# A change to a kernel

A Trainium2 kernel in Tile for eight cores. Each change is traced through the code before it is run; then its result is given, and at the end why.

## The inputs

From the reference program:

~~~python
kernel_name = 'mk_prb_d1_jaxref_r8_e1c778'
~~~

The reference program's inputs, by name, type and shape, before any split over the cores:

~~~text
L0_attn_x: bfloat16 [1, 1024, 256]
L0_attn_Wq: bfloat16 [256, 256]
L0_attn_Wk: bfloat16 [256, 256]
L0_attn_Wv: bfloat16 [256, 256]
L0_attn_Wg: bfloat16 [256, 16]
L0_attn_bg: bfloat16 [16]
L0_attn_Wo: bfloat16 [256, 256]
L0_attn_bo: bfloat16 [256]
L0_ffn_W_q: bfloat16 [256, 128]
L0_ffn_keys: bfloat16 [2, 64, 64]
L0_ffn_down_embed: bfloat16 [512, 256]
L0_ffn_up_embed: bfloat16 [512, 256]
L0_ffn_gate_w: bfloat16 [256, 1024]
L0_ffn_up_w: bfloat16 [256, 1024]
L0_ffn_down_w: bfloat16 [1024, 256]
~~~

## The kernel

This version passes the check below.

~~~python
import numpy as np
import ml_dtypes
from concourse import bass, mybir
from concourse.libnrt import get_dma_mask_from_physical, logical_to_physical_core_id
BF = mybir.dt.bfloat16
F32 = mybir.dt.float32
ALU = mybir.AluOpType
ACTF = mybir.ActivationFunctionType
def input_shard_spec():
    return {"L0_attn_x": (None, ("core_a", "core_b", "hbm"), None)}
def _consts():
    p = np.arange(128)
    ident = np.eye(128, dtype=np.float32)
    mask = (p[:, None] <= p[None, :]).astype(np.float32)
    sel = (p[:, None] % 16 == p[None, :] % 16).astype(np.float32)
    bm = (p[:, None] // 16 == np.arange(16)[None, :] % 8).astype(np.float32)
    cb = np.concatenate([ident, mask, sel, bm], axis=1).astype(ml_dtypes.bfloat16)
    t = np.arange(1024)
    inv = 1.0 / 10000.0 ** (np.arange(8, dtype=np.float64) / 8.0)
    fr = t[:, None] * inv[None, :]
    c, s = np.cos(fr), np.sin(fr)
    pc = np.zeros((1024, 33), np.float32)
    pc[:, 0:8] = c
    pc[:, 8:16] = c
    pc[:, 16:24] = s
    pc[:, 24:32] = -s
    ms = np.zeros((64, 128), np.float32)
    for core in range(8):
        src = p // 16
        pc[core * 128:(core + 1) * 128, 32] = np.where(src < core, 0.0, -1e4)
        c2 = np.arange(8)
        ms[core * 8:core * 8 + 8] = (src[None, :] <= c2[:, None]) & (c2[:, None] < core)
    return cb, pc, ms
def kernel(tc, ins, outs):
    nc = tc.nc
    out = outs[0]
    x = ins["L0_attn_x"][0]
    cb_np, pc_np, ms_np = _consts()
    cb_d = nc.inline_tensor(cb_np, name="cb_d")
    pc_d = nc.inline_tensor(pc_np, name="pc_d")
    ms_d = nc.inline_tensor(ms_np, name="ms_d")
    V = nc.vector
    A = nc.scalar
    Po = nc.gpsimd
    mm = nc.tensor.matmul
    SY = mybir.DependencyInfo(mybir.DependencyClass.Sync, mybir.DependencyReason.DATA)
    NS = mybir.DependencyInfo(mybir.DependencyClass.NoSync, mybir.DependencyReason.DATA)
    with tc.sbuf_pool(name="sb", bufs=1) as sb, tc.psum_pool(name="ps", bufs=1) as ps:
        def T(name, shape, dt=BF):
            return sb.tile(shape, dt, name=name)
        def P(tag, shape, dt, bufs, name):
            return ps.tile(shape, dt, tag=tag, bufs=bufs, name=name)
        Lall = T("Lall", [8, 16], F32)
        R = T("R", [128, 272])
        qall = T("qall", [128, 8, 128])
        every = T("every", [128, 8, 256])
        cb = T("cb", [128, 400])
        mbias = T("mbias", [128, 128])
        U = T("U", [128, 128], F32)
        epsc = T("epsc", [128, 1], F32)
        onec = T("onec", [128, 1], F32)
        mone = T("mone", [128, 1], F32)
        pc = T("pc", [128, 33], F32)
        ms = T("ms", [8, 128], F32)
        tabb = T("tabb", [128, 32])
        xB = T("xB", [128, 256])
        W1 = T("W1", [128, 2, 784])
        brow = T("brow", [1, 272])
        Wr = T("Wr", [128, 2, 128])
        kk = T("kk", [128, 2, 64])
        de = T("de", [128, 4, 256])
        ue = T("ue", [128, 4, 256])
        gw = T("gw", [128, 2, 1024])
        uw = T("uw", [128, 2, 1024])
        dw = T("dw", [128, 8, 256])
        Wo = T("Wo", [128, 2, 256])
        warm = T("warm", [128, 512])
        ident, mask, sel, bm = cb[:, 0:128], cb[:, 128:256], cb[:, 256:384], cb[:, 384:400]
        ones_row = cb[0:1, 128:256]
        ld = nc.sync.dma_start
        la = nc.scalar.dma_start
        lg = nc.gpsimd.dma_start
        tr = nc.tensor.transpose
        r2 = lambda w: w.rearrange("(k p) n -> p k n", p=128)
        row = lambda w: w.rearrange("(o n) -> o n", o=1)
        cc_ctx = tc.collective(replica_groups=[list(range(8))], shared_outs=[Lall[:], R[:], qall[:], every[:]], sems=4)
        with cc_ctx as cc:
         with tc.manual_schedule():
            ld(out=xB[:], in_=x)
            ld(out=cb[:], in_=cb_d[:])
            la(out=de[:], in_=r2(ins["L0_ffn_down_embed"]))
            ld(out=W1[:, :, 0:256], in_=r2(ins["L0_attn_Wk"]))
            la(out=W1[:, :, 528:784], in_=r2(ins["L0_attn_Wq"]))
            nc.scalar.preload_act_table_set("natural_log_exp_and_others")
            ld(out=W1[:, :, 272:528], in_=r2(ins["L0_attn_Wv"]))
            ld(out=brow[:, 0:16], in_=row(ins["L0_attn_bg"]))
            pid = nc.sync.partition_id()
            ld(out=pc[:], in_=pc_d[bass.ds(pid * 128, 128), :])
            ld(out=ms[:], in_=ms_d[bass.ds(pid * 8, 8), :])
            ld(out=ue[:], in_=r2(ins["L0_ffn_up_embed"]))
            gwv, uwv, dwv = (r2(ins["L0_ffn_" + n]) for n in ("gate_w", "up_w", "down_w"))
            ld(out=gw[:, :, 0:512], in_=gwv[:, :, 0:512])
            lg(out=W1[:, :, 256:272], in_=r2(ins["L0_attn_Wg"]))
            lg(out=Wr[:], in_=r2(ins["L0_ffn_W_q"]))
            lg(out=kk[0:64, :, :], in_=ins["L0_ffn_keys"].rearrange("t d k -> d t k"))
            lg(out=kk[64:128, :, :], in_=ins["L0_ffn_keys"].rearrange("t d k -> d t k"))
            lg(out=brow[:, 16:272], in_=row(ins["L0_attn_bo"]))
            pq = T("pq", [128, 272])
            pk = T("pk", [128, 272])
            Z = T("Z", [128, 2, 64, 2])
            V.memset(warm[:], 0.0)
            V.memset(epsc[:], 1e-5)
            V.memset(onec[:], 1.0)
            V.memset(pq[:, 256:272], 0.0)
            V.memset(pk[:, 256:272], 0.0)
            V.memset(Z[:], 0.0)
            dpid = nc.vector.partition_id()
            wps = P("acc", [128, 512], F32, 1, "wps")
            def dummy(n, w=512):
                for _ in range(n):
                    mm(wps[:, 0:w], lhsT=warm[:, 0:128], rhs=warm[:, 0:w], start=True, stop=True)
            dummy(6)
            Po.tensor_copy(U[:], mask)
            Po.tensor_scalar(mbias[:], mask, -1.0, 1e30, ALU.add, ALU.mult)
            st = T("st", [128, 6], F32)
            mv = T("mv", [128, 2], F32)
            lv = T("lv", [128, 1], F32)
            rs = T("rs", [128, 1], F32)
            xn = T("xn", [128, 256])
            V.bn_stats(st[:], xB[:])
            V.bn_aggr(mv[:], st[:])
            A.activation(lv[:], mv[:, 1:2], ACTF.Ln, bias=epsc[:], scale=1.0)
            A.activation(rs[:], lv[:], ACTF.Exp, scale=-0.5)
            dT0 = P("sc", [128, 512], BF, 4, "dT0")
            dT1 = P("sc", [128, 512], BF, 4, "dT1")
            deT = T("deT", [128, 2, 512])
            for k, d_ in enumerate((dT0, dT1)):
                for e in range(4):
                    tr(d_[:, 128 * e:128 * e + 128], de[:, e, 128 * k:128 * k + 128], ident)
            V.tensor_scalar(xn[:], xB[:], mv[:, 0:1], rs[:], ALU.subtract, ALU.mult)
            A.copy(deT[:, 0], dT0[:])
            A.copy(deT[:, 1], dT1[:])
            xT_ps = P("m", [128, 2, 128], BF, 3, "xTp")
            xT = T("xT", [128, 2, 128])
            for k in range(2):
                tr(xT_ps[:, k, :], xn[:, 128 * k:128 * k + 128], ident)
            V.tensor_copy(xT[:], xT_ps[:])
            kg = P("sc", [128, 272], F32, 4, "kg")
            vq = P("sc", [128, 512], F32, 4, "vq")
            qr_ps = P("m", [128, 128], F32, 3, "qrp")
            for k in range(2):
                mm(kg[:], lhsT=xT[:, k, :], rhs=W1[:, k, 0:272], start=(k == 0), stop=False)
            mm(kg[:, 256:272], lhsT=ones_row, rhs=brow[:, 0:16], start=False, stop=True)
            for k in range(2):
                mm(vq[:], lhsT=xT[:, k, :], rhs=W1[:, k, 272:784], start=(k == 0), stop=(k == 1))
            for k in range(2):
                mm(qr_ps[:], lhsT=Wr[:, k, :], rhs=xT[:, k, :], start=(k == 0), stop=(k == 1))
            eg = T("eg", [128, 16], F32)
            lnb = T("lnb", [128, 16], F32)
            G = T("G", [128, 16], F32)
            Lm = T("Lm", [1, 16], F32)
            qb = T("qb", [128, 256])
            qm = T("qm", [128, 128])
            v1 = T("v1", [128, 16, 17])
            hb = lambda a, n: a.unsqueeze(2).broadcast_to([128, 16, n])
            def rope_tiles(nm):
                return (T(nm + "t2", [128, 2, 16, 16]), T(nm + "r", [128, 256]), T(nm + "r1", [128, 256]),
                        T(nm + "E", [128, 256]))
            def rope_mul(eng, t2, src, tab):
                s4 = src.rearrange("p (h d) -> p h d", d=16).unsqueeze(1).broadcast_to([128, 2, 16, 16])
                tb = tab.rearrange("p (a d) -> p a d", a=2).unsqueeze(2).broadcast_to([128, 2, 16, 16])
                eng.tensor_tensor(t2[:], s4, tb, ALU.mult)
            def rope_add(eng, t2, r):
                t1 = t2[:, 1].rearrange("p h (a d) -> p h a d", a=2)
                r4 = r[:].rearrange("p (h a d) -> p h a d", a=2, d=8)
                t0 = t2[:, 0].rearrange("p h (a d) -> p h a d", a=2)
                eng.tensor_tensor(r4, t0, t1[:, :, ::-1, :], ALU.add)
            kt2, kr, kr1, kE = rope_tiles("k")
            qt2, qr, qr1, qE = rope_tiles("q")
            Po.tensor_copy(tabb[:], pc[:, 0:32])
            A.activation(eg[:], kg[:, 256:272], ACTF.Exp, scale=-1.0)
            V.tensor_scalar(eg[:], eg[:], 0.25, 1.0 / 0.9995 - 1.0, ALU.min, ALU.max)
            A.activation(lnb[:], eg[:], ACTF.Ln, bias=1.0)
            rope_mul(V, kt2, kg[:, 0:256], pc[:, 0:32])
            dps = P("m", [128, 32], F32, 3, "dps")
            mm(dps[:, 0:16], lhsT=U[:], rhs=lnb[:], start=True, stop=True)
            mm(dps[0:1, 16:32], lhsT=onec[:], rhs=lnb[:], start=True, stop=True, skip_group_check=True)
            A.copy(qb[:], vq[:, 256:512])
            qm_i = A.copy(qm[:], qr_ps[:])
            A.activation(G[:], dps[:, 0:16], ACTF.Exp)
            rope_add(V, kt2, kr)
            A.activation(kE[:], kr[:], ACTF.Exp)
            A.copy(Lm[:], dps[0:1, 16:32])
            for t_, v_, c0 in ((gw, gwv, 512), (uw, uwv, 0), (uw, uwv, 512)):
                i_ = ld(out=t_[:, :, c0:c0 + 512], in_=v_[:, :, c0:c0 + 512])
                tc.add_manual_dep(i_.ins, qm_i.ins.name, SY, reason="pace loads")
            incQ = cc.remote_dma_broadcast_einops(qall[:], qm[:], remote_sem=cc.sems[3], repeat="R p f -> S p R f")
            incL = cc.remote_dma_broadcast_einops(Lall[:], Lm[:], remote_sem=cc.sems[0], repeat="R p f -> S (R p) f")
            rope_mul(Po, qt2, qb[:], tabb[:])
            V.tensor_scalar(kr1[:], kr[:], 1.0, None, ALU.add)
            V.tensor_tensor(v1[:, :, 0:16], vq[:, 0:256].rearrange("p (h d) -> p h d", d=16), hb(G[:], 16), ALU.mult)
            V.scalar_tensor_tensor(pk[:, 0:256], kE[:], 1.0, kr1[:], ALU.min, ALU.max)
            V.tensor_copy(v1[:, :, 16], G[:])
            dummy(4)
            sl = P("m", [16, 272], F32, 3, "sl")
            for h in range(16):
                mm(sl[:, 17 * h:17 * h + 17], lhsT=pk[:, 16 * h:16 * h + 16], rhs=v1[:, h, :], start=True, stop=True,
                   skip_group_check=True)
            tk_ps = P("m", [128, 4, 128], BF, 3, "tkp")
            for a in range(4):
                c0 = 128 * (a // 2) + 16 * (a % 2)
                tr(tk_ps[:, a, :], pk[:, c0:c0 + 128], ident)
            slb = T("slb", [16, 272])
            rope_add(V, qt2, qr)
            V.tensor_scalar(qr1[:], qr[:], 1.0, None, ALU.add)
            A.activation(qE[:], qr[:], ACTF.Exp)
            sl_i = A.copy(slb[:], sl[:])
            for t_, v_ in ((Wo[:], r2(ins["L0_attn_Wo"])), (dw[:, 0:4], dwv[:, 0:4]), (dw[:, 4:8], dwv[:, 4:8])):
                i_ = ld(out=t_, in_=v_)
                tc.add_manual_dep(i_.ins, sl_i.ins.name, SY, reason="pace loads")
            incR = cc.remote_dma_broadcast_einops(R[:], slb[:], remote_sem=cc.sems[1], repeat="R p f -> S (R p) f")
            cc.wait_inc(cc.sems[3], incQ, acquire=[qall[:]])
            qv = qall[:].rearrange("p (s r) f -> p s (r f)", s=2)
            for hf in range(2):
                sl_ = slice(64 * hf, 64 * hf + 64)
                V.tensor_copy(Z[sl_, :, :, hf], qv[sl_, :, bass.ds(dpid * 64, 64)])
            V.scalar_tensor_tensor(pq[:, 0:256], qE[:], 1.0, qr1[:], ALU.min, ALU.max)
            kT = T("kT", [128, 4, 128])
            qT = T("qT", [128, 4, 128])
            A.copy(kT[:], tk_ps[:])
            r_ps = P("m", [128, 2, 64], F32, 3, "rps")
            for s in range(2):
                mm(r_ps[:, s, :], lhsT=Z[:, s].rearrange("p m f -> p (m f)"), rhs=kk[:, s, :], start=True, stop=True,
                   skip_group_check=True)
            rr = T("rr", [128, 2, 64], F32)
            scs = [P("sc", [128, 4, 128], F32, 4, f"sc{i}") for i in range(4)]
            for i in range(2, 4):
                mm(scs[i][:], lhsT=ident, rhs=mbias[:].unsqueeze(1).broadcast_to([128, 4, 128]), start=True, stop=False,
                   skip_group_check=True)
            tq_ps = P("m", [128, 4, 128], BF, 3, "tqp")
            for a in range(4):
                c0 = 128 * (a // 2) + 16 * (a % 2)
                tr(tq_ps[:, a, :], pq[:, c0:c0 + 128], ident)
            V.tensor_copy(qT[:], tq_ps[:])
            A.copy(rr[:], r_ps[:])
            S = T("S", [128, 8, 64], F32)
            Po.tensor_tensor(S[:], rr[:, 0, 0:8].unsqueeze(2).broadcast_to([128, 8, 64]),
                             rr[:, 1].unsqueeze(1).broadcast_to([128, 8, 64]), ALU.add)
            m8 = T("m8", [128, 2, 8], F32)
            all8 = T("all8", [128, 8, 8], F32)
            top = T("top", [128, 8], F32)
            ns0 = T("ns0", [128, 1], F32)
            ez = T("ez", [128, 8], F32)
            Zs = T("Zs", [128, 1], F32)
            nlz = T("nlz", [128, 1], F32)
            for s in range(2):
                V.max(m8[:, s, :], rr[:, s, :])
            V.tensor_tensor(all8[:], m8[:, 0].unsqueeze(2).broadcast_to([128, 8, 8]),
                            m8[:, 1].unsqueeze(1).broadcast_to([128, 8, 8]), ALU.add)
            Pm = T("Pm", [128, 16, 128])
            Pv = Pm[:].rearrange("p (i h) t -> p i h t", i=4)
            for a in range(4):
                for i in range(4):
                    mm(scs[i][:, a, :], lhsT=kT[32 * i:32 * i + 16, a, :], rhs=qT[32 * i:32 * i + 16, a, :],
                       start=(i < 2), stop=True, tile_position=(32 * i, 0), skip_group_check=True)
            cc.wait_inc(cc.sems[0], incL, acquire=[Lall[:]])
            fps = P("m", [128, 16], F32, 3, "fps")
            mm(fps[:], lhsT=ms[:], rhs=Lall[:], start=True, stop=True)
            Fm = T("Fm", [128, 16], F32)
            A.activation(Fm[:], fps[:], ACTF.Exp, bias=pc[:, 32:33], scale=-1.0)
            cc.wait_inc(cc.sems[1], incR, acquire=[R[:]])
            FR = T("FR", [128, 16, 17])
            V.tensor_tensor(FR[:], R[:].rearrange("p (h e) -> p h e", e=17), hb(Fm[:], 17), ALU.mult)
            sps = P("m", [128, 16, 17], F32, 3, "sps")
            mm(sps[:], lhsT=sel, rhs=FR[:], start=True, stop=True)
            for i in (2, 3):
                A.activation(Pv[:, i], scs[i][:], ACTF.Relu)
            V.tensor_tensor(Pv[:, 0], scs[0][:], mask.unsqueeze(1).broadcast_to([128, 4, 128]), ALU.mult)
            SinM = T("SinM", [128, 16, 17])
            V.tensor_tensor(SinM[:], sps[:], hb(bm, 17), ALU.mult)
            V.tensor_tensor(Pv[:, 1], scs[1][:], mask.unsqueeze(1).broadcast_to([128, 4, 128]), ALU.mult)
            V.max(top[:], all8[:].rearrange("p a b -> p (a b)"))
            V.tensor_scalar(ns0[:], top[:, 0:1], -1.0, None, ALU.mult)
            A.activation(ez[:], top[:], ACTF.Exp, bias=ns0[:], accum_out=Zs[:])
            A.activation(nlz[:], Zs[:], ACTF.Ln)
            V.tensor_tensor(nlz[:], ns0[:], nlz[:], ALU.subtract)
            ES = T("ES", [128, 512], F32)
            Sf = S[:].rearrange("p a b -> p (a b)")
            A.activation(ES[:], Sf, ACTF.Exp, bias=nlz[:])
            num = P("m", [128, 272], F32, 3, "num")
            first = True
            for i in (2, 0, 3, 1):
                for a in range(4):
                    h = 8 * (a // 2) + 2 * i + (a % 2)
                    mm(num[:, 17 * h:17 * h + 17], lhsT=Pv[:, i, a, :], rhs=v1[:, h, :], start=first, stop=False,
                       skip_group_check=True)
                    first = False
            for j in range(2):
                mm(num[:, 136 * j:136 * j + 136], lhsT=qT[:, 2 * j, :], rhs=SinM[:, 8 * j:8 * j + 8, :], start=False,
                   stop=True, skip_group_check=True)
            g_ps = P("sc", [128, 4, 128], F32, 4, "gps")
            for e in range(4):
                for k in range(2):
                    mm(g_ps[:, e, :], lhsT=deT[:, k, 128 * e:128 * e + 128], rhs=xT[:, k, :], start=(k == 0),
                       stop=(k == 1), skip_group_check=True)
            hT = T("hT", [128, 8, 128])
            sg = T("sg", [128, 8, 128])
            def mlp_in(w, half, nm):
                t_ = P("sc", [128, 4, 128], F32, 4, nm)
                for c in range(4):
                    i0 = 128 * (4 * half + c)
                    for k in range(2):
                        mm(t_[:, c, :], lhsT=w[:, k, i0:i0 + 128], rhs=xT[:, k, :], start=(k == 0), stop=(k == 1),
                           skip_group_check=True)
                return t_
            gp0 = mlp_in(gw, 0, "gp0")
            up0 = mlp_in(uw, 0, "up0")
            gp1 = mlp_in(gw, 1, "gp1")
            nv = num[:].rearrange("p (h e) -> p h e", e=17)
            den = T("den", [128, 16], F32)
            rec = T("rec", [128, 16], F32)
            y = T("y", [128, 256])
            V.scalar_tensor_tensor(den[:], G[:], 1e-6, nv[:, :, 16], ALU.mult, ALU.add)
            V.reciprocal(rec[:], den[:])
            V.tensor_tensor(y[:].rearrange("p (h d) -> p h d", d=16), nv[:, :, 0:16], hb(rec[:], 16), ALU.mult)
            yps = P("m", [128, 2, 128], BF, 3, "yps")
            yT = T("yT", [128, 2, 128])
            for k in range(2):
                tr(yps[:, k, :], y[:, 128 * k:128 * k + 128], ident)
            gs = T("gs", [128, 4, 128])
            A.activation(gs[:], g_ps[:], ACTF.Silu)
            W = T("W", [128, 512])
            sw = T("sw", [128, 1], F32)
            V.scalar_tensor_tensor(W[:], Sf, top[:, 7:8], ES[:], ALU.is_ge, ALU.mult, accum_out=sw[:])
            V.tensor_copy(yT[:], yps[:])
            V.tensor_scalar(sw[:], sw[:], -1.0, 1.0, ALU.mult, ALU.add)
            V.tensor_tensor(W[:, 511:512], W[:, 511:512], sw[:], ALU.add)
            up1 = mlp_in(uw, 1, "up1")
            wT_ps = P("m", [128, 4, 128], BF, 3, "wTp")
            for e in range(4):
                tr(wT_ps[:, e, :], W[:, 128 * e:128 * e + 128], ident)
            A.activation(sg[:, 0:4], gp0[:], ACTF.Silu)
            A.activation(sg[:, 4:8], gp1[:], ACTF.Silu)
            HT = T("HT", [128, 4, 128])
            V.tensor_tensor(hT[:, 0:4], sg[:, 0:4], up0[:], ALU.mult)
            V.tensor_tensor(HT[:], gs[:], wT_ps[:], ALU.mult)
            V.tensor_tensor(hT[:, 4:8], sg[:, 4:8], up1[:], ALU.mult)
            acc = P("acc", [128, 256], F32, 1, "acc")
            mm(acc[:], lhsT=ident, rhs=xB[:], start=True, stop=False)
            mm(acc[:], lhsT=ones_row, rhs=brow[:, 16:272], start=False, stop=False)
            for k in range(2):
                mm(acc[:], lhsT=yT[:, k, :], rhs=Wo[:, k, :], start=False, stop=False)
            for c in range(4):
                mm(acc[:], lhsT=hT[:, c, :], rhs=dw[:, c, :], start=False, stop=False)
            for e in range(4):
                mm(acc[:], lhsT=HT[:, e, :], rhs=ue[:, e, :], start=False, stop=False)
            for c in range(4, 8):
                mm(acc[:], lhsT=hT[:, c, :], rhs=dw[:, c, :], start=False, stop=(c == 7))
            o = T("o", [128, 256])
            V.tensor_copy(o[:], acc[:])
         for arm in tc.SwitchCoreId([mybir.EngineType.Pool, mybir.EngineType.SP], n=128):
             rank = arm.logical % 8
             dst = logical_to_physical_core_id(arm.logical - rank, 0)
             cc.remote_dma(every[:, rank, :], o[:], remote_sem=cc.sems[2], pid=dst % 8, routing_id=arm.pa.rid,
                           dma_engine_mask=get_dma_mask_from_physical(arm.pa.phys, dst))
             if rank == 0:
                 cc.wait_inc(cc.sems[2], 96, acquire=[every[:]])
                 nc.sync.dma_start(out=out[0].rearrange("(r p) f -> p r f", r=8), in_=every[:])
~~~

## The check

Each version is built for the chip and then run in the instruction-level simulator with its race detector on. The run must end, and the outputs must be finite and agree with the reference within bounds. A version can fail by a data race, a semaphore race, a deadlock, NaN or inf, wrong values, a read of memory that it has not written, or a refusal by the build. The simulator fills memory that was never written with NaN and refuses most reads of bytes that still belong to an earlier tile. Tile gives a tile its slot at its first write; tiles of one tag take their slots in the order in which the code first writes them, while other ready work may be reordered; a deadlock over slots is found when the kernel is built.

## Change 1, to the kernel above

~~~diff
--- before.py
+++ after.py
@@ -1,7 +1,6 @@
 import numpy as np
 import ml_dtypes
 from concourse import bass, mybir
-from concourse.libnrt import get_dma_mask_from_physical, logical_to_physical_core_id
 BF = mybir.dt.bfloat16
 F32 = mybir.dt.float32
 ALU = mybir.AluOpType
@@ -19,11 +18,13 @@
     inv = 1.0 / 10000.0 ** (np.arange(8, dtype=np.float64) / 8.0)
     fr = t[:, None] * inv[None, :]
     c, s = np.cos(fr), np.sin(fr)
-    pc = np.zeros((1024, 33), np.float32)
+    pc = np.zeros((1024, 35), np.float32)
     pc[:, 0:8] = c
     pc[:, 8:16] = c
     pc[:, 16:24] = s
     pc[:, 24:32] = -s
+    pc[:, 33] = np.tile(p % 32 < 16, 8)
+    pc[:, 34] = np.tile(p % 32 >= 16, 8)
     ms = np.zeros((64, 128), np.float32)
     for core in range(8):
         src = p // 16
@@ -43,29 +44,31 @@
     A = nc.scalar
     Po = nc.gpsimd
     mm = nc.tensor.matmul
+    tr = nc.tensor.transpose
     SY = mybir.DependencyInfo(mybir.DependencyClass.Sync, mybir.DependencyReason.DATA)
-    NS = mybir.DependencyInfo(mybir.DependencyClass.NoSync, mybir.DependencyReason.DATA)
+    NP = 4
+    PP = 128 // NP
     with tc.sbuf_pool(name="sb", bufs=1) as sb, tc.psum_pool(name="ps", bufs=1) as ps:
         def T(name, shape, dt=BF):
             return sb.tile(shape, dt, name=name)
-        def P(tag, shape, dt, bufs, name):
-            return ps.tile(shape, dt, tag=tag, bufs=bufs, name=name)
+        def P(tag, shape, dt, name):
+            return ps.tile(shape, dt, tag=tag, bufs={"sc": 4, "m": 3, "acc": 1}[tag], name=name)
         Lall = T("Lall", [8, 16], F32)
         R = T("R", [128, 272])
         qall = T("qall", [128, 8, 128])
         every = T("every", [128, 8, 256])
         cb = T("cb", [128, 400])
+        U = T("U", [128, 128], F32)
         mbias = T("mbias", [128, 128])
-        U = T("U", [128, 128], F32)
         epsc = T("epsc", [128, 1], F32)
         onec = T("onec", [128, 1], F32)
-        mone = T("mone", [128, 1], F32)
-        pc = T("pc", [128, 33], F32)
+        pc = T("pc", [128, 35], F32)
         ms = T("ms", [8, 128], F32)
-        tabb = T("tabb", [128, 32])
-        xB = T("xB", [128, 256])
+        tab = T("tab", [128, 32])
+        bgb = T("bgb", [128, 16])
+        xz = T("xz", [128, 256])
         W1 = T("W1", [128, 2, 784])
-        brow = T("brow", [1, 272])
+        bo = T("bo", [1, 256])
         Wr = T("Wr", [128, 2, 128])
         kk = T("kk", [128, 2, 64])
         de = T("de", [128, 4, 256])
@@ -77,45 +80,43 @@
         warm = T("warm", [128, 512])
         ident, mask, sel, bm = cb[:, 0:128], cb[:, 128:256], cb[:, 256:384], cb[:, 384:400]
         ones_row = cb[0:1, 128:256]
+        xB = xz[:, 0:256]
         ld = nc.sync.dma_start
         la = nc.scalar.dma_start
         lg = nc.gpsimd.dma_start
-        tr = nc.tensor.transpose
         r2 = lambda w: w.rearrange("(k p) n -> p k n", p=128)
         row = lambda w: w.rearrange("(o n) -> o n", o=1)
-        cc_ctx = tc.collective(replica_groups=[list(range(8))], shared_outs=[Lall[:], R[:], qall[:], every[:]], sems=4)
-        with cc_ctx as cc:
-         with tc.manual_schedule():
-            ld(out=xB[:], in_=x)
-            ld(out=cb[:], in_=cb_d[:])
+        hb = lambda a, n: a.unsqueeze(2).broadcast_to([128, 16, n])
+        cc_ctx = tc.collective(replica_groups=[list(range(8))], shared_outs=[Lall[:], R[:], qall[:], every[:]],
+                               sems=3 + NP)
+        with cc_ctx as cc, tc.manual_schedule():
+            ld(out=xB, in_=x)
+            la(out=cb[:], in_=cb_d[:])
+            la(out=W1[:, :, 0:256], in_=r2(ins["L0_attn_Wk"]))
             la(out=de[:], in_=r2(ins["L0_ffn_down_embed"]))
-            ld(out=W1[:, :, 0:256], in_=r2(ins["L0_attn_Wk"]))
-            la(out=W1[:, :, 528:784], in_=r2(ins["L0_attn_Wq"]))
             nc.scalar.preload_act_table_set("natural_log_exp_and_others")
-            ld(out=W1[:, :, 272:528], in_=r2(ins["L0_attn_Wv"]))
-            ld(out=brow[:, 0:16], in_=row(ins["L0_attn_bg"]))
             pid = nc.sync.partition_id()
             ld(out=pc[:], in_=pc_d[bass.ds(pid * 128, 128), :])
+            ld(out=W1[:, :, 528:784], in_=r2(ins["L0_attn_Wq"]))
+            ld(out=bgb[:], in_=row(ins["L0_attn_bg"]).broadcast_to([128, 16]))
+            lg(out=W1[:, :, 256:272], in_=r2(ins["L0_attn_Wg"]))
+            lg(out=W1[:, :, 272:528], in_=r2(ins["L0_attn_Wv"]))
+            lg(out=Wr[:], in_=r2(ins["L0_ffn_W_q"]))
+            ld(out=kk[0:64, :, :], in_=ins["L0_ffn_keys"].rearrange("t d k -> d t k"))
+            lg(out=kk[64:128, :, :], in_=ins["L0_ffn_keys"].rearrange("t d k -> d t k"))
             ld(out=ms[:], in_=ms_d[bass.ds(pid * 8, 8), :])
             ld(out=ue[:], in_=r2(ins["L0_ffn_up_embed"]))
+            lg(out=bo[:], in_=row(ins["L0_attn_bo"]))
             gwv, uwv, dwv = (r2(ins["L0_ffn_" + n]) for n in ("gate_w", "up_w", "down_w"))
-            ld(out=gw[:, :, 0:512], in_=gwv[:, :, 0:512])
-            lg(out=W1[:, :, 256:272], in_=r2(ins["L0_attn_Wg"]))
-            lg(out=Wr[:], in_=r2(ins["L0_ffn_W_q"]))
-            lg(out=kk[0:64, :, :], in_=ins["L0_ffn_keys"].rearrange("t d k -> d t k"))
-            lg(out=kk[64:128, :, :], in_=ins["L0_ffn_keys"].rearrange("t d k -> d t k"))
-            lg(out=brow[:, 16:272], in_=row(ins["L0_attn_bo"]))
-            pq = T("pq", [128, 272])
-            pk = T("pk", [128, 272])
+            pq = T("pq", [128, 256])
+            pk = T("pk", [128, 256])
             Z = T("Z", [128, 2, 64, 2])
             V.memset(warm[:], 0.0)
             V.memset(epsc[:], 1e-5)
             V.memset(onec[:], 1.0)
-            V.memset(pq[:, 256:272], 0.0)
-            V.memset(pk[:, 256:272], 0.0)
             V.memset(Z[:], 0.0)
             dpid = nc.vector.partition_id()
-            wps = P("acc", [128, 512], F32, 1, "wps")
+            wps = P("acc", [128, 512], F32, "wps")
             def dummy(n, w=512):
                 for _ in range(n):
                     mm(wps[:, 0:w], lhsT=warm[:, 0:128], rhs=warm[:, 0:w], start=True, stop=True)
@@ -126,49 +127,51 @@
             mv = T("mv", [128, 2], F32)
             lv = T("lv", [128, 1], F32)
             rs = T("rs", [128, 1], F32)
-            xn = T("xn", [128, 256])
-            V.bn_stats(st[:], xB[:])
+            xc = T("xc", [128, 256])
+            D = T("D", [128, 128])
+            V.bn_stats(st[:], xB)
             V.bn_aggr(mv[:], st[:])
             A.activation(lv[:], mv[:, 1:2], ACTF.Ln, bias=epsc[:], scale=1.0)
             A.activation(rs[:], lv[:], ACTF.Exp, scale=-0.5)
-            dT0 = P("sc", [128, 512], BF, 4, "dT0")
-            dT1 = P("sc", [128, 512], BF, 4, "dT1")
-            deT = T("deT", [128, 2, 512])
-            for k, d_ in enumerate((dT0, dT1)):
-                for e in range(4):
-                    tr(d_[:, 128 * e:128 * e + 128], de[:, e, 128 * k:128 * k + 128], ident)
-            V.tensor_scalar(xn[:], xB[:], mv[:, 0:1], rs[:], ALU.subtract, ALU.mult)
-            A.copy(deT[:, 0], dT0[:])
-            A.copy(deT[:, 1], dT1[:])
-            xT_ps = P("m", [128, 2, 128], BF, 3, "xTp")
+            V.tensor_scalar(xc[:], xB, mv[:, 0:1], None, ALU.subtract)
+            cT_ps = P("m", [128, 2, 128], BF, "cTp")
+            cT = T("cT", [128, 2, 128])
+            for k in range(2):
+                tr(cT_ps[:, k, :], xc[:, 128 * k:128 * k + 128], ident)
+            V.tensor_copy(cT[:], cT_ps[:])
+            kg = P("sc", [128, 272], F32, "kg")
+            vq = P("sc", [128, 512], F32, "vq")
+            for k in range(2):
+                mm(kg[:, 0:256], lhsT=cT[:, k, :], rhs=W1[:, k, 0:256], start=(k == 0), stop=(k == 1))
+            for k in range(2):
+                mm(kg[:, 256:272], lhsT=cT[:, k, :], rhs=W1[:, k, 256:272], start=(k == 0), stop=(k == 1),
+                   skip_group_check=True)
+            V.tensor_scalar(tab[:], pc[:, 0:32], rs[:], None, ALU.mult)
+            V.tensor_scalar(D[:], ident, rs[:], None, ALU.mult)
+            xT_ps = P("m", [128, 2, 128], F32, "xTp")
             xT = T("xT", [128, 2, 128])
             for k in range(2):
-                tr(xT_ps[:, k, :], xn[:, 128 * k:128 * k + 128], ident)
-            V.tensor_copy(xT[:], xT_ps[:])
-            kg = P("sc", [128, 272], F32, 4, "kg")
-            vq = P("sc", [128, 512], F32, 4, "vq")
-            qr_ps = P("m", [128, 128], F32, 3, "qrp")
-            for k in range(2):
-                mm(kg[:], lhsT=xT[:, k, :], rhs=W1[:, k, 0:272], start=(k == 0), stop=False)
-            mm(kg[:, 256:272], lhsT=ones_row, rhs=brow[:, 0:16], start=False, stop=True)
-            for k in range(2):
-                mm(vq[:], lhsT=xT[:, k, :], rhs=W1[:, k, 272:784], start=(k == 0), stop=(k == 1))
-            for k in range(2):
-                mm(qr_ps[:], lhsT=Wr[:, k, :], rhs=xT[:, k, :], start=(k == 0), stop=(k == 1))
+                mm(xT_ps[:, k, :], lhsT=xc[:, 128 * k:128 * k + 128], rhs=D[:], start=True, stop=True,
+                   skip_group_check=True)
+            for k in range(2):
+                mm(vq[:, 256:512], lhsT=cT[:, k, :], rhs=W1[:, k, 528:784], start=(k == 0), stop=(k == 1))
+            for k in range(2):
+                mm(vq[:, 0:256], lhsT=cT[:, k, :], rhs=W1[:, k, 272:528], start=(k == 0), stop=(k == 1),
+                   skip_group_check=True)
             eg = T("eg", [128, 16], F32)
             lnb = T("lnb", [128, 16], F32)
             G = T("G", [128, 16], F32)
+            Gr = T("Gr", [128, 16], F32)
             Lm = T("Lm", [1, 16], F32)
             qb = T("qb", [128, 256])
             qm = T("qm", [128, 128])
             v1 = T("v1", [128, 16, 17])
-            hb = lambda a, n: a.unsqueeze(2).broadcast_to([128, 16, n])
             def rope_tiles(nm):
                 return (T(nm + "t2", [128, 2, 16, 16]), T(nm + "r", [128, 256]), T(nm + "r1", [128, 256]),
                         T(nm + "E", [128, 256]))
-            def rope_mul(eng, t2, src, tab):
+            def rope_mul(eng, t2, src):
                 s4 = src.rearrange("p (h d) -> p h d", d=16).unsqueeze(1).broadcast_to([128, 2, 16, 16])
-                tb = tab.rearrange("p (a d) -> p a d", a=2).unsqueeze(2).broadcast_to([128, 2, 16, 16])
+                tb = tab[:].rearrange("p (a d) -> p a d", a=2).unsqueeze(2).broadcast_to([128, 2, 16, 16])
                 eng.tensor_tensor(t2[:], s4, tb, ALU.mult)
             def rope_add(eng, t2, r):
                 t1 = t2[:, 1].rearrange("p h (a d) -> p h a d", a=2)
@@ -177,72 +180,94 @@
                 eng.tensor_tensor(r4, t0, t1[:, :, ::-1, :], ALU.add)
             kt2, kr, kr1, kE = rope_tiles("k")
             qt2, qr, qr1, qE = rope_tiles("q")
-            Po.tensor_copy(tabb[:], pc[:, 0:32])
-            A.activation(eg[:], kg[:, 256:272], ACTF.Exp, scale=-1.0)
+            rope_mul(V, kt2, kg[:, 0:256])
+            V.scalar_tensor_tensor(eg[:], kg[:, 256:272], rs[:], bgb[:], ALU.mult, ALU.add)
+            A.copy(xT[:], xT_ps[:])
+            A.activation(eg[:], eg[:], ACTF.Exp, scale=-1.0)
+            A.copy(qb[:], vq[:, 256:512])
+            qr_ps = P("m", [128, 128], F32, "qrp")
+            for k in range(2):
+                mm(qr_ps[:], lhsT=Wr[:, k, :], rhs=xT[:, k, :], start=(k == 0), stop=(k == 1))
+            rope_add(V, kt2, kr)
             V.tensor_scalar(eg[:], eg[:], 0.25, 1.0 / 0.9995 - 1.0, ALU.min, ALU.max)
+            V.tensor_scalar(kr1[:], kr[:], 1.0, None, ALU.add)
             A.activation(lnb[:], eg[:], ACTF.Ln, bias=1.0)
-            rope_mul(V, kt2, kg[:, 0:256], pc[:, 0:32])
-            dps = P("m", [128, 32], F32, 3, "dps")
+            A.activation(kE[:], kr[:], ACTF.Exp)
+            dps = P("m", [128, 32], F32, "dps")
             mm(dps[:, 0:16], lhsT=U[:], rhs=lnb[:], start=True, stop=True)
             mm(dps[0:1, 16:32], lhsT=onec[:], rhs=lnb[:], start=True, stop=True, skip_group_check=True)
-            A.copy(qb[:], vq[:, 256:512])
             qm_i = A.copy(qm[:], qr_ps[:])
             A.activation(G[:], dps[:, 0:16], ACTF.Exp)
-            rope_add(V, kt2, kr)
-            A.activation(kE[:], kr[:], ACTF.Exp)
             A.copy(Lm[:], dps[0:1, 16:32])
-            for t_, v_, c0 in ((gw, gwv, 512), (uw, uwv, 0), (uw, uwv, 512)):
+            for t_, v_, c0 in ((gw, gwv, 0), (gw, gwv, 512), (uw, uwv, 0), (uw, uwv, 512)):
                 i_ = ld(out=t_[:, :, c0:c0 + 512], in_=v_[:, :, c0:c0 + 512])
-                tc.add_manual_dep(i_.ins, qm_i.ins.name, SY, reason="pace loads")
-            incQ = cc.remote_dma_broadcast_einops(qall[:], qm[:], remote_sem=cc.sems[3], repeat="R p f -> S p R f")
-            incL = cc.remote_dma_broadcast_einops(Lall[:], Lm[:], remote_sem=cc.sems[0], repeat="R p f -> S (R p) f")
-            rope_mul(Po, qt2, qb[:], tabb[:])
-            V.tensor_scalar(kr1[:], kr[:], 1.0, None, ALU.add)
-            V.tensor_tensor(v1[:, :, 0:16], vq[:, 0:256].rearrange("p (h d) -> p h d", d=16), hb(G[:], 16), ALU.mult)
-            V.scalar_tensor_tensor(pk[:, 0:256], kE[:], 1.0, kr1[:], ALU.min, ALU.max)
-            V.tensor_copy(v1[:, :, 16], G[:])
-            dummy(4)
-            sl = P("m", [16, 272], F32, 3, "sl")
+                if c0 or t_ is uw:
+                    tc.add_manual_dep(i_.ins, qm_i.ins.name, SY, reason="pace loads")
+            rope_mul(Po, qt2, qb[:])
+            incQ = cc.remote_dma_broadcast_einops(qall[:], qm[:], remote_sem=cc.sems[0], repeat="R p f -> S p R f")
+            incL = cc.remote_dma_broadcast_einops(Lall[:], Lm[:], remote_sem=cc.sems[1], repeat="R p f -> S (R p) f")
+            V.scalar_tensor_tensor(pk[:], kE[:], 1.0, kr1[:], ALU.min, ALU.max)
+            V.tensor_scalar(Gr[:], G[:], rs[:], None, ALU.mult)
+            V.tensor_tensor(v1[:, :, 0:16], vq[:, 0:256].rearrange("p (h d) -> p h d", d=16), hb(Gr[:], 16), ALU.mult)
+            A.copy(v1[:, :, 16], G[:])
+            dT_ps = P("sc", [128, 2, 512], BF, "dTp")
+            deT = T("deT", [128, 2, 512])
+            for k in range(2):
+                for e in range(4):
+                    tr(dT_ps[:, k, 128 * e:128 * e + 128], de[:, e, 128 * k:128 * k + 128], ident)
+            A.copy(deT[:, 0], dT_ps[:, 0])
+            A.copy(deT[:, 1], dT_ps[:, 1])
+            tk_ps = P("m", [128, 2, 128], BF, "tkp")
+            for j in range(2):
+                tr(tk_ps[:, j, :], pk[:, 128 * j:128 * j + 128], ident)
+            sl = P("m", [16, 272], F32, "sl")
             for h in range(16):
                 mm(sl[:, 17 * h:17 * h + 17], lhsT=pk[:, 16 * h:16 * h + 16], rhs=v1[:, h, :], start=True, stop=True,
                    skip_group_check=True)
-            tk_ps = P("m", [128, 4, 128], BF, 3, "tkp")
-            for a in range(4):
-                c0 = 128 * (a // 2) + 16 * (a % 2)
-                tr(tk_ps[:, a, :], pk[:, c0:c0 + 128], ident)
             slb = T("slb", [16, 272])
+            sl_i = A.copy(slb[:], sl[:])
+            incR = cc.remote_dma_broadcast_einops(R[:], slb[:], remote_sem=cc.sems[2], repeat="R p f -> S (R p) f")
+            for t_, v_ in ((Wo[:], r2(ins["L0_attn_Wo"])), (dw[:, 0:4], dwv[:, 0:4]), (dw[:, 4:8], dwv[:, 4:8])):
+                i_ = ld(out=t_, in_=v_)
+                tc.add_manual_dep(i_.ins, sl_i.ins.name, SY, reason="pace loads")
             rope_add(V, qt2, qr)
             V.tensor_scalar(qr1[:], qr[:], 1.0, None, ALU.add)
             A.activation(qE[:], qr[:], ACTF.Exp)
-            sl_i = A.copy(slb[:], sl[:])
-            for t_, v_ in ((Wo[:], r2(ins["L0_attn_Wo"])), (dw[:, 0:4], dwv[:, 0:4]), (dw[:, 4:8], dwv[:, 4:8])):
-                i_ = ld(out=t_, in_=v_)
-                tc.add_manual_dep(i_.ins, sl_i.ins.name, SY, reason="pace loads")
-            incR = cc.remote_dma_broadcast_einops(R[:], slb[:], remote_sem=cc.sems[1], repeat="R p f -> S (R p) f")
-            cc.wait_inc(cc.sems[3], incQ, acquire=[qall[:]])
+            cc.wait_inc(cc.sems[0], incQ, acquire=[qall[:]])
             qv = qall[:].rearrange("p (s r) f -> p s (r f)", s=2)
             for hf in range(2):
                 sl_ = slice(64 * hf, 64 * hf + 64)
                 V.tensor_copy(Z[sl_, :, :, hf], qv[sl_, :, bass.ds(dpid * 64, 64)])
-            V.scalar_tensor_tensor(pq[:, 0:256], qE[:], 1.0, qr1[:], ALU.min, ALU.max)
-            kT = T("kT", [128, 4, 128])
-            qT = T("qT", [128, 4, 128])
-            A.copy(kT[:], tk_ps[:])
-            r_ps = P("m", [128, 2, 64], F32, 3, "rps")
+            V.scalar_tensor_tensor(pq[:], qE[:], 1.0, qr1[:], ALU.min, ALU.max)
+            r_ps = P("m", [128, 2, 64], F32, "rps")
             for s in range(2):
                 mm(r_ps[:, s, :], lhsT=Z[:, s].rearrange("p m f -> p (m f)"), rhs=kk[:, s, :], start=True, stop=True,
                    skip_group_check=True)
+            kT = T("kT", [128, 2, 2, 128])
+            qT = T("qT", [128, 2, 128])
+            for o_ in range(2):
+                A.activation(kT[:, :, o_, :], tk_ps[:], ACTF.Identity, scale=pc[:, 33 + o_:34 + o_])
             rr = T("rr", [128, 2, 64], F32)
-            scs = [P("sc", [128, 4, 128], F32, 4, f"sc{i}") for i in range(4)]
-            for i in range(2, 4):
+            A.copy(rr[:], r_ps[:])
+            tq_ps = P("m", [128, 2, 128], BF, "tqp")
+            for j in range(2):
+                tr(tq_ps[:, j, :], pq[:, 128 * j:128 * j + 128], ident)
+            cc.wait_inc(cc.sems[1], incL, acquire=[Lall[:]])
+            fps = P("m", [128, 16], F32, "fps")
+            mm(fps[:], lhsT=ms[:], rhs=Lall[:], start=True, stop=True)
+            Fm = T("Fm", [128, 16])
+            A.activation(Fm[:], fps[:], ACTF.Exp, bias=pc[:, 32:33], scale=-1.0)
+            V.tensor_copy(qT[:], tq_ps[:])
+            scs = [P("sc", [128, 4, 128], F32, f"sc{i}") for i in range(4)]
+            for i in (1, 3):
                 mm(scs[i][:], lhsT=ident, rhs=mbias[:].unsqueeze(1).broadcast_to([128, 4, 128]), start=True, stop=False,
                    skip_group_check=True)
-            tq_ps = P("m", [128, 4, 128], BF, 3, "tqp")
-            for a in range(4):
-                c0 = 128 * (a // 2) + 16 * (a % 2)
-                tr(tq_ps[:, a, :], pq[:, c0:c0 + 128], ident)
-            V.tensor_copy(qT[:], tq_ps[:])
-            A.copy(rr[:], r_ps[:])
+            for j in range(2):
+                for o_ in range(2):
+                    for i in range(4):
+                        r_ = slice(32 * i, 32 * i + 32)
+                        mm(scs[i][:, 2 * j + o_, :], lhsT=kT[r_, j, o_, :], rhs=qT[r_, j, :], start=(i % 2 == 0), stop=True,
+                           tile_position=(32 * i, 0), skip_group_check=True)
             S = T("S", [128, 8, 64], F32)
             Po.tensor_tensor(S[:], rr[:, 0, 0:8].unsqueeze(2).broadcast_to([128, 8, 64]),
                              rr[:, 1].unsqueeze(1).broadcast_to([128, 8, 64]), ALU.add)
@@ -252,70 +277,57 @@
             ns0 = T("ns0", [128, 1], F32)
             ez = T("ez", [128, 8], F32)
             Zs = T("Zs", [128, 1], F32)
-            nlz = T("nlz", [128, 1], F32)
+            rz = T("rz", [128, 1], F32)
             for s in range(2):
                 V.max(m8[:, s, :], rr[:, s, :])
             V.tensor_tensor(all8[:], m8[:, 0].unsqueeze(2).broadcast_to([128, 8, 8]),
                             m8[:, 1].unsqueeze(1).broadcast_to([128, 8, 8]), ALU.add)
-            Pm = T("Pm", [128, 16, 128])
-            Pv = Pm[:].rearrange("p (i h) t -> p i h t", i=4)
-            for a in range(4):
-                for i in range(4):
-                    mm(scs[i][:, a, :], lhsT=kT[32 * i:32 * i + 16, a, :], rhs=qT[32 * i:32 * i + 16, a, :],
-                       start=(i < 2), stop=True, tile_position=(32 * i, 0), skip_group_check=True)
-            cc.wait_inc(cc.sems[0], incL, acquire=[Lall[:]])
-            fps = P("m", [128, 16], F32, 3, "fps")
-            mm(fps[:], lhsT=ms[:], rhs=Lall[:], start=True, stop=True)
-            Fm = T("Fm", [128, 16], F32)
-            A.activation(Fm[:], fps[:], ACTF.Exp, bias=pc[:, 32:33], scale=-1.0)
-            cc.wait_inc(cc.sems[1], incR, acquire=[R[:]])
+            cc.wait_inc(cc.sems[2], incR, acquire=[R[:]])
             FR = T("FR", [128, 16, 17])
             V.tensor_tensor(FR[:], R[:].rearrange("p (h e) -> p h e", e=17), hb(Fm[:], 17), ALU.mult)
-            sps = P("m", [128, 16, 17], F32, 3, "sps")
+            V.max(top[:], all8[:].rearrange("p a b -> p (a b)"))
+            V.tensor_scalar(ns0[:], top[:, 0:1], -1.0, None, ALU.mult)
+            sps = P("m", [128, 16, 17], F32, "sps")
             mm(sps[:], lhsT=sel, rhs=FR[:], start=True, stop=True)
-            for i in (2, 3):
-                A.activation(Pv[:, i], scs[i][:], ACTF.Relu)
-            V.tensor_tensor(Pv[:, 0], scs[0][:], mask.unsqueeze(1).broadcast_to([128, 4, 128]), ALU.mult)
+            Pm = T("Pm", [128, 4, 4, 128])
+            mk4 = mask.unsqueeze(1).broadcast_to([128, 4, 128])
+            V.tensor_tensor(Pm[:, 0], scs[0][:], mk4, ALU.mult)
             SinM = T("SinM", [128, 16, 17])
             V.tensor_tensor(SinM[:], sps[:], hb(bm, 17), ALU.mult)
-            V.tensor_tensor(Pv[:, 1], scs[1][:], mask.unsqueeze(1).broadcast_to([128, 4, 128]), ALU.mult)
-            V.max(top[:], all8[:].rearrange("p a b -> p (a b)"))
-            V.tensor_scalar(ns0[:], top[:, 0:1], -1.0, None, ALU.mult)
+            V.tensor_tensor(Pm[:, 2], scs[2][:], mk4, ALU.mult)
+            A.activation(Pm[:, 1], scs[1][:], ACTF.Relu)
+            A.activation(Pm[:, 3], scs[3][:], ACTF.Relu)
             A.activation(ez[:], top[:], ACTF.Exp, bias=ns0[:], accum_out=Zs[:])
-            A.activation(nlz[:], Zs[:], ACTF.Ln)
-            V.tensor_tensor(nlz[:], ns0[:], nlz[:], ALU.subtract)
             ES = T("ES", [128, 512], F32)
             Sf = S[:].rearrange("p a b -> p (a b)")
-            A.activation(ES[:], Sf, ACTF.Exp, bias=nlz[:])
-            num = P("m", [128, 272], F32, 3, "num")
+            A.activation(ES[:], Sf, ACTF.Exp, bias=ns0[:])
+            num = P("m", [128, 272], F32, "num")
             first = True
-            for i in (2, 0, 3, 1):
+            for i in range(4):
                 for a in range(4):
                     h = 8 * (a // 2) + 2 * i + (a % 2)
-                    mm(num[:, 17 * h:17 * h + 17], lhsT=Pv[:, i, a, :], rhs=v1[:, h, :], start=first, stop=False,
+                    mm(num[:, 17 * h:17 * h + 17], lhsT=Pm[:, i, a, :], rhs=v1[:, h, :], start=first, stop=False,
                        skip_group_check=True)
                     first = False
             for j in range(2):
-                mm(num[:, 136 * j:136 * j + 136], lhsT=qT[:, 2 * j, :], rhs=SinM[:, 8 * j:8 * j + 8, :], start=False,
+                mm(num[:, 136 * j:136 * j + 136], lhsT=qT[:, j, :], rhs=SinM[:, 8 * j:8 * j + 8, :], start=False,
                    stop=True, skip_group_check=True)
-            g_ps = P("sc", [128, 4, 128], F32, 4, "gps")
-            for e in range(4):
-                for k in range(2):
-                    mm(g_ps[:, e, :], lhsT=deT[:, k, 128 * e:128 * e + 128], rhs=xT[:, k, :], start=(k == 0),
-                       stop=(k == 1), skip_group_check=True)
             hT = T("hT", [128, 8, 128])
             sg = T("sg", [128, 8, 128])
             def mlp_in(w, half, nm):
-                t_ = P("sc", [128, 4, 128], F32, 4, nm)
+                t_ = P("sc", [128, 4, 128], F32, nm)
                 for c in range(4):
                     i0 = 128 * (4 * half + c)
                     for k in range(2):
                         mm(t_[:, c, :], lhsT=w[:, k, i0:i0 + 128], rhs=xT[:, k, :], start=(k == 0), stop=(k == 1),
                            skip_group_check=True)
                 return t_
-            gp0 = mlp_in(gw, 0, "gp0")
-            up0 = mlp_in(uw, 0, "up0")
-            gp1 = mlp_in(gw, 1, "gp1")
+            W = T("W", [128, 512])
+            sw = T("sw", [128, 1], F32)
+            V.scalar_tensor_tensor(W[:], Sf, top[:, 7:8], ES[:], ALU.is_ge, ALU.mult, accum_out=sw[:])
+            V.tensor_tensor(sw[:], Zs[:], sw[:], ALU.subtract)
+            V.tensor_tensor(W[:, 511:512], W[:, 511:512], sw[:], ALU.add)
+            V.reciprocal(rz[:], Zs[:])
             nv = num[:].rearrange("p (h e) -> p h e", e=17)
             den = T("den", [128, 16], F32)
             rec = T("rec", [128, 16], F32)
@@ -323,46 +335,52 @@
             V.scalar_tensor_tensor(den[:], G[:], 1e-6, nv[:, :, 16], ALU.mult, ALU.add)
             V.reciprocal(rec[:], den[:])
             V.tensor_tensor(y[:].rearrange("p (h d) -> p h d", d=16), nv[:, :, 0:16], hb(rec[:], 16), ALU.mult)
-            yps = P("m", [128, 2, 128], BF, 3, "yps")
+            gp0 = mlp_in(gw, 0, "gp0")
+            up0 = mlp_in(uw, 0, "up0")
+            gp1 = mlp_in(gw, 1, "gp1")
+            A.activation(sg[:, 0:4], gp0[:], ACTF.Silu)
+            yps = P("m", [128, 2, 128], BF, "yps")
             yT = T("yT", [128, 2, 128])
             for k in range(2):
                 tr(yps[:, k, :], y[:, 128 * k:128 * k + 128], ident)
+            V.tensor_copy(yT[:], yps[:])
+            g_ps = P("m", [128, 4, 128], F32, "gps")
+            for e in range(4):
+                for k in range(2):
+                    mm(g_ps[:, e, :], lhsT=deT[:, k, 128 * e:128 * e + 128], rhs=xT[:, k, :], start=(k == 0),
+                       stop=(k == 1), skip_group_check=True)
+            up1 = mlp_in(uw, 1, "up1")
+            wT_ps = P("m", [128, 4, 128], BF, "wTp")
+            for e in range(4):
+                tr(wT_ps[:, e, :], W[:, 128 * e:128 * e + 128], ident)
+            A.activation(sg[:, 4:8], gp1[:], ACTF.Silu)
             gs = T("gs", [128, 4, 128])
             A.activation(gs[:], g_ps[:], ACTF.Silu)
-            W = T("W", [128, 512])
-            sw = T("sw", [128, 1], F32)
-            V.scalar_tensor_tensor(W[:], Sf, top[:, 7:8], ES[:], ALU.is_ge, ALU.mult, accum_out=sw[:])
-            V.tensor_copy(yT[:], yps[:])
-            V.tensor_scalar(sw[:], sw[:], -1.0, 1.0, ALU.mult, ALU.add)
-            V.tensor_tensor(W[:, 511:512], W[:, 511:512], sw[:], ALU.add)
-            up1 = mlp_in(uw, 1, "up1")
-            wT_ps = P("m", [128, 4, 128], BF, 3, "wTp")
-            for e in range(4):
-                tr(wT_ps[:, e, :], W[:, 128 * e:128 * e + 128], ident)
-            A.activation(sg[:, 0:4], gp0[:], ACTF.Silu)
-            A.activation(sg[:, 4:8], gp1[:], ACTF.Silu)
             HT = T("HT", [128, 4, 128])
             V.tensor_tensor(hT[:, 0:4], sg[:, 0:4], up0[:], ALU.mult)
+            V.tensor_tensor(hT[:, 4:8], sg[:, 4:8], up1[:], ALU.mult)
             V.tensor_tensor(HT[:], gs[:], wT_ps[:], ALU.mult)
-            V.tensor_tensor(hT[:, 4:8], sg[:, 4:8], up1[:], ALU.mult)
-            acc = P("acc", [128, 256], F32, 1, "acc")
-            mm(acc[:], lhsT=ident, rhs=xB[:], start=True, stop=False)
-            mm(acc[:], lhsT=ones_row, rhs=brow[:, 16:272], start=False, stop=False)
+            acc = P("acc", [128, 256], F32, "acc")
+            mm(acc[:], lhsT=ident, rhs=xB, start=True, stop=False)
+            mm(acc[:], lhsT=ones_row, rhs=bo[:], start=False, stop=False)
             for k in range(2):
                 mm(acc[:], lhsT=yT[:, k, :], rhs=Wo[:, k, :], start=False, stop=False)
-            for c in range(4):
-                mm(acc[:], lhsT=hT[:, c, :], rhs=dw[:, c, :], start=False, stop=False)
+            for c in range(8):
+                mm(acc[:], lhsT=hT[:, c, :], rhs=dw[:, c, :], start=False, stop=(c == 7))
+            ex = P("m", [128, 256], F32, "ex")
             for e in range(4):
-                mm(acc[:], lhsT=HT[:, e, :], rhs=ue[:, e, :], start=False, stop=False)
-            for c in range(4, 8):
-                mm(acc[:], lhsT=hT[:, c, :], rhs=dw[:, c, :], start=False, stop=(c == 7))
+                mm(ex[:], lhsT=HT[:, e, :], rhs=ue[:, e, :], start=(e == 0), stop=(e == 3))
             o = T("o", [128, 256])
-            V.tensor_copy(o[:], acc[:])
-         for arm in tc.SwitchCoreId([mybir.EngineType.Pool, mybir.EngineType.SP], n=128):
-             rank = arm.logical % 8
-             dst = logical_to_physical_core_id(arm.logical - rank, 0)
-             cc.remote_dma(every[:, rank, :], o[:], remote_sem=cc.sems[2], pid=dst % 8, routing_id=arm.pa.rid,
-                           dma_engine_mask=get_dma_mask_from_physical(arm.pa.phys, dst))
-             if rank == 0:
-                 cc.wait_inc(cc.sems[2], 96, acquire=[every[:]])
-                 nc.sync.dma_start(out=out[0].rearrange("(r p) f -> p r f", r=8), in_=every[:])
+            ob = T("ob", [128, 256], F32)
+            A.copy(ob[:], acc[:])
+            V.scalar_tensor_tensor(o[:], ex[:], rz[:], ob[:], ALU.mult, ALU.add)
+            ov = out[0].rearrange("(r p) f -> p r f", r=8)
+            incs = []
+            for n in range(NP):
+                p_ = slice(PP * n, PP * n + PP)
+                incs.append(cc.remote_dma_broadcast_einops(every[p_], o[p_, :], remote_sem=cc.sems[3 + n],
+                                                           repeat="R p f -> S p R f"))
+            for n in range(NP):
+                p_ = slice(PP * n, PP * n + PP)
+                cc.wait_inc(cc.sems[3 + n], incs[n], acquire=[every[p_]])
+                nc.sync.dma_start(out=ov[p_], in_=every[p_])
~~~

### Trace

1. Hunks in order.
 - Imports: the physical-core helpers go.
 - Constants: `pc` grows from 33 to 35 columns; 33 and 34 are half-of-32 masks.
 - Tiles: `NP = 4`, `PP = 32`; `P` takes bufs per tag (sc 4, m 3, acc 1). `mone`, `tabb` and `brow` go; `tab`, `bgb`, `bo` and `xz` come, with `xB` a slice of `xz`. There are 7 semaphores.
 - Loads: new queues and order. `pq` and `pk` shrink to 256 columns, and their pad memsets go.
 - Norm: `xc`, `cT`, `D`; `rs` is folded into `tab`, `eg`, `Gr` and `D`. `kg` and `vq` are split into column groups; `xT_ps` becomes F32.
 - Middle: `dT_ps` is one tile under "sc"; `dummy(4)` goes; the semaphores are renumbered.
 - Scores: K=32 with a masked `kT` [128,2,2,128]; the bias sits in banks 1 and 3. `Fm` becomes BF.
 - Router: unnormalised `ES`, with `rz` applied at the end.
 - MLP: `g_ps` moves to tag "m"; a new tile `ex`.
 - Tail: four 32-partition broadcasts of `o`, and every core stores `out`.

2. Is each new name written before its first read? `tab` and `D` come from `pc`, `ident` and `rs`, and `rs` from `A.activation(rs[:], ...)` above them. `bgb` and `bo` are loaded. `pc[:, 33]` is `np.tile(p % 32 < 16, 8)`, length 1024, and the core loop sets only column 32. `pk[:]` is written in full by `V.scalar_tensor_tensor(pk[:], ...)`, and the transposes read 0:128 and 128:256 only. The removed pad columns 256:272 have no reader left.

3. Is the algebra of `rs` right? Raw k is `cT.T @ Wk`. The rope is linear and `tab = pc*rs`, so k and q are normalised per token partition. The gate is `kg*rs + bgb`, replacing the removed ones-row matmul. v takes `Gr = G*rs`, while column 16 of `v1` keeps `G`, since it must not carry `rs`. `xT_ps = xc.T @ diag(rs)` is the normalised transpose that `Wr`, the gate and up projections and `deT` need. The extra bf16 roundings of `tab`, `D` and `Fm` are each about 2^-9 relative, the size of roundings already present.

4. Does a second `start=True` in one bank destroy data? In `kg`, columns 0:256 finish both k steps, then 256:272 starts. The Trainium skill's page on PSUM states that the first flag clears bits, not data, over the bank. The first group adds nothing afterwards, so it survives. `vq` runs 256:512 to its end, then 0:256. The two `xT_ps` halves are single matmuls. None of these groups is open while another starts.

5. Slots of "m", in first-write order: cTp 0, xTp 1, qrp 2, dps 0, tkp 1, sl 2, rps 0, tqp 2, fps 1, then sps, num, yps, gps, wTp, ex. Releases:
 - dps needs the `cT` copy; tkp the `xT` copy; sl the `qm` copy; rps `G` and `Lm`.
 - tqp needs `slb`; fps both `kT` activations; sps `rr`; num the `qT` copy.
 - yps needs `Fm`; gps `SinM`; wTp `den` and `y`; ex the `yT` copy.
 Each releasing read precedes the waiting write in the code and depends on nothing after it.

6. Slots of "sc": kg, vq, dTp, then the first writes are sc1 and sc3 (bias loop), sc0, sc2. sc1 takes the fourth slot. sc3, sc0 and sc2 need `kg`, `vq` and `dT_ps` free; their readers (`rope_mul`, `eg`, `qb`, `v1`, `deT`) are all earlier. gp0, up0, gp1 and up1 need the four `Pm` reads, which precede `num` on the tensor queue by data. `dT_ps` is 2*512*2 = 2048 bytes, one bank; 4+3+1 = 8 banks.

7. Can in-order queues lock? Vector: `rope_add` for k, the `eg` clip (needs Scalar's Exp), `kr1`, `pk` (needs `kE`), `Gr` (needs `G`). Scalar: `xT`, Exp, `qb`, `lnb`, `kE`, `qm`, `G`. `lnb` needs the clip, which sits before `pk`; `kE` needs `kr`, which sits before the clip. Scalar's `qm` needs `qr_ps`, which needs only `xT` and `Wr`. `G` needs `dps`, which needs `lnb`. Pool: `rope_mul`, `incQ`, `incL`, ..., `S`; `rope_mul` needs only `qb` and `tab`. In the tail, Vector's `W` needs `ES`, and Scalar reaches `ES` after two Relus and `ez`, none needing `W`; `den` needs `num`, and `num` needs `Pm` and `SinM`, both issued earlier. No cycle closes.

8. Can cores wait on each other? The data that the sends of `qm`, `Lm` and `slb` carry need nothing remote: the `slb` chain is `pk`, `v1`, `sl`. The first wait for a peer's data (`qall`, for `Z`) comes after `slb` in Vector and Scalar order. Each core therefore computes the data of its three sends before it can block on a peer's data.

9. Scores. For j=0, o_=0, i=0: rows 0:32 with `kT` zero on rows 16:31 give head 0 in `scs[0][:, 0]`. For j=0, o_=1, i=2: rows 64:96, live half 80:95, head 5; `h = 8*0+2*2+1 = 5`. For j=1, o_=1, i=3: rows 112:127 of block 1, head 15; the formula gives 8+6+1 = 15. Pairing matches `v1[:, h, :]`.

10. Bias in banks 1 and 3: the bias matmul with `start=True` covers all 512 columns, and the scores use `start=(i % 2 == 0)`, which is False for 1 and 3. Those two take Relu; 0 and 2 take the `mk4` multiply. Do row tiles meet in one bank? Bank i gets only row group i, apart from the bias matmul. The bias occupies all four row groups, so it shares rows with the later tile and is not a separate row tile running beside it; matmuls complete in program order.

11. `num`: start is True only at i=0, a=0 (h=0). The other heads find clear bits and overwrite; the two `SinM` matmuls then add. `qT[:, j]` rows are 16*h_local+d, matching `bm` (`p // 16 == h % 8`). The old slice `qT[:, 2 * j]` had `c0 = 128*j`, the same block.

12. Router: `ES = exp(S - top0)`, `Zs` is the sum over the top 8, and `sw = Zs - sum(W)` replaces `1 - sum`. Everything scales by `Zs`, and `ex*rz` undoes it per token. `HT` is linear in `W`, so scaling after the `ue` matmul is exact. `V.scalar_tensor_tensor(o[:], ex[:], rz[:], ob[:], ...)` has one PSUM tensor input, `ex`; `ob` is in SBUF.

13. Loads: `gw` 0:512 has no pacing dependency, but is still written before `gp0` through Tile's tracking. `kk` is filled by two queues on disjoint halves.

14. Tail: wait n uses `cc.sems[3 + n]` with `incs[n]`; n = 0 to 3 gives 3 to 6 within 7, one transfer each, so no other increment can meet a wait. Slices 0:32 to 96:128 cover `every`. The pattern `"R p f -> S p R f"` is the one `qall` uses. Each store reads `every[p_]` after its acquire. All cores now store `out`; whether `out` is private to a core is not in the printed lines, though all write equal values.

15. Forecast: no fault survives. The riskiest new access is the four-piece `every` broadcast, closed by `cc.wait_inc(cc.sems[3 + n], incs[n], acquire=[every[p_]])`. The remaining doubts are the bf16 rounding of `rs` and the store by every core. A pass is expected.

Verdict before the run: it passes the check (chance of passing: 82 in 100).

### Result

The version passed the check.

## Why change 1 passed

A near version deadlocked:

~~~text
concourse.bass_interp.DeadlockException: Deadlock detected!
Tile sc2_308 (needed by I-314, InstMatmult from kernel.py::268) is waiting for a slot of tag 'sc' of pool 'ps' (bufs=4); all of that tag's slots are held by dTp_245, sc0_306, sc1_307, sc3_309.
If the tiles on a line above must be live at the same time, raise bufs= for their tag or give some of them another tag.
Core 0, ins I-315, InstMatmult from kernel.py::268 deadlocked waiting for instruction I-314, InstMatmult from kernel.py::268 to start in instruction I-315
Core 0, ins I-316, InstMatmult from kernel.py::268 deadlocked waiting for instruction I-315, InstMatmult from kernel.py::268 to start in instruction I-316
[cut]
~~~

From that version to this one (the hunks that bear on the fault; 3 others are left out):

~~~diff
--- before.py
+++ after.py
@@ -217,4 +216,6 @@
                 for e in range(4):
                     tr(dT_ps[:, k, 128 * e:128 * e + 128], de[:, e, 128 * k:128 * k + 128], ident)
+            A.copy(deT[:, 0], dT_ps[:, 0])
+            A.copy(deT[:, 1], dT_ps[:, 1])
             tk_ps = P("m", [128, 2, 128], BF, "tkp")
             for j in range(2):
@@ -297,10 +298,8 @@
             A.activation(Pm[:, 1], scs[1][:], ACTF.Relu)
             A.activation(Pm[:, 3], scs[3][:], ACTF.Relu)
-            A.copy(deT[:, 0], dT_ps[:, 0])
             A.activation(ez[:], top[:], ACTF.Exp, bias=ns0[:], accum_out=Zs[:])
             ES = T("ES", [128, 512], F32)
             Sf = S[:].rearrange("p a b -> p (a b)")
             A.activation(ES[:], Sf, ACTF.Exp, bias=ns0[:])
-            A.copy(deT[:, 1], dT_ps[:, 1])
             num = P("m", [128, 272], F32, "num")
             first = True
~~~

The riskiest place is tag "sc", with four slots. Tile gives slots in first-write order: `kg`, `vq`, `dTp`, `sc1`, `sc3`, `sc0`, `sc2`. The fourth slot goes to `sc1`, so the last three scores must reuse the slots of `kg`, `vq` and `dTp`.

`dT_ps` is freed only by its two readers. Here `A.copy(deT[:, 0], dT_ps[:, 0])` and `A.copy(deT[:, 1], dT_ps[:, 1])` follow the transposes directly, and they need nothing from the scores.

In the near version both copies stood on the Scalar queue behind `A.activation(Pm[:, 1], scs[1][:], ACTF.Relu)`. That Relu needs all four 128-column blocks of `scs[1]`. The Tensor queue is in order: in the first pass i=2 opens `sc2`, and later passes of the loop write more of `sc1`. So `sc2` waited for `dTp`, `dTp` for the copies, the copies for the Relu, and the Relu for matmuls queued behind `sc2`. The message shows the slot end of this ring: `sc2_308` waits, and the holders are `dTp_245`, `sc0_306`, `sc1_307`, `sc3_309`. The copies and the Relu are read from the diff and the code.

The deciding rule, that a slot frees only after its tile's last use (for `dTp`, its last reader), is not spelled out in the message; it fits `dTp_245` still being listed as a holder while its two copies wait in the Scalar queue. The build gave no program, so nothing reached a chip.

The trace in hindsight. Step 6 decided it: it listed the "sc" first writes in the right order and noted that the readers of `kg`, `vq` and `dT_ps`, `deT` among them, are all earlier. That is the very point on which the near version broke. Step 7's queue walk supports it. Step 14 left the sharing of `out` open, as lines not printed; the simulator accepted every core storing, and the bf16 doubt of step 15 stayed within bounds. Neither says anything about a chip. Step 15 named the `every` broadcast as riskiest, while the near version failed at the "sc" slots.

To carry over. When a PSUM tile shares a tag with tiles opened later that must wait for its slot, check that its last reader sits on its in-order queue ahead of any instruction that needs those later tiles or matmuls queued behind their first writes.
